# A change to a kernel

A Trainium2 kernel in raw Bass. Each change is traced through the code before it is run; then its result is given, and at the end why.

## The inputs

From the reference program:

~~~python
kernel_name = 'mk_seq_postln_d1_jaxref_r8_0e5d3e'
~~~

The reference program's inputs, by name, type and shape:

~~~text
L0_attn_x: float32 [4, 512, 128]
L0_attn_wq: float32 [128, 128]
L0_attn_wk: float32 [128, 128]
L0_attn_wv: float32 [128, 128]
L0_attn_wgq: float32 [128, 64]
L0_attn_wgk: float32 [128, 64]
L0_attn_wgv: float32 [128, 64]
L0_attn_r_out_w: float32 [64, 128]
L0_attn_gate_local_w: float32 [16, 8]
L0_attn_gate_remote_w: float32 [16, 8]
L0_attn_w_out: float32 [128, 128]
L0_ffn_W1: float32 [8, 128, 512]
L0_ffn_b1: float32 [8, 512]
L0_ffn_W2: float32 [8, 512, 128]
L0_ffn_b2: float32 [8, 128]
~~~

## The kernel

This version passes the check below. Parts that the changes do not touch are left out, as marked.

~~~python
from contextlib import ExitStack
import concourse.bass as bass
from concourse import mybir
ALU = mybir.AluOpType
ACT = mybir.ActivationFunctionType
AX = mybir.AxisListType
F32 = mybir.dt.float32
BF16 = mybir.dt.bfloat16
I32 = mybir.dt.int32
U32 = mybir.dt.uint32
P = 128
NEG = -1.0e30
ROUND = 12582912.0
def bass_windowed_latent_attention_hash_moe(
    nc, x, wq, wk, wv, wgq, wgk, wgv, r_out_w, gate_l, gate_r, w_out, W1, b1, W2, b2, out, seg,
):
    NB, S, D = x.shape
    H, HD = gate_l.shape
    LD = wgq.shape[1]
    LH = LD // HD
    W = 32
    NL = 64
    CH = S // NL
    LB = P // CH
    GO = 2 * P
    VG = W * 2 + 2 * 16
    E, _, F = W1.shape
    FC = F // P
    KT_ = S // P
    T = NB * KT_
    BLK = P // W
    HP = H // 2
    LP = LH // 2
    PW = 2 * HD + 2
    SCALE = float(HD) ** -0.5
    EPS = 1e-5
    SEG = seg.shape[0] // E
    XW = D + 1
    EARLY = T - KT_
    FULL = (EARLY * P - E * (P - 1) + P - 1) // P
    HEAD = FULL - 1
    WR = 3
    TS = 40
    GT = P // TS
    TT = -(-E // GT)
    LAST = (T * P + E * (P - TS - 1)) // P
    NT2 = LAST - FULL
    ENTRIES = NT2 + 1
    SLOTS = LAST + 1
    ORDER = [1, 2, 3, 0, 4, 5, 6, 7]
    with ExitStack() as ctx:
        def sb(name, shape, dt=F32):
            return ctx.enter_context(nc.sbuf_tensor(name, shape, dt))
        def bank(name, dt=F32):
            return ctx.enter_context(nc.psum_tensor(name, [P, 512], dt))
        def sem(name):
            return ctx.enter_context(nc.semaphore(name))
# ... lines 58 to 66 left out
        half = sb("half", [P, 2])
# ... lines 68 to 75 left out
        KT = sb("KT", [P, 2, S])
        QT = sb("QT", [P, 2, S])
# ... lines 78 to 80 left out
        GQT = sb("GQT", [P, 2, S])
# ... lines 82 to 107 left out
        before = sb("before", [P, P], BF16)
# ... lines 109 to 123 left out
        Z = E
# ... lines 125 to 152 left out
        w1f = sb("w1f", [P, WR, 2, F])
        w1a, w1b, w2a, w2b = (sb(n, [P, F]) for n in ("w1a", "w1b", "w2a", "w2b"))
        xs = sb("xs", [P, D])
        xsT = sb("xsT", [P, P])
        ha = sb("ha", [P, FC, P])
        hb = sb("hb", [P, FC, P])
        hc = sb("hc", [P, FC, P])
        xb = sb("xb", [P, D])
# ... lines 161 to 164 left out
        rstd2 = sb("rstd2", [P, FULL])
        yo = sb("yo", [P, FULL, D])
        idx = sb("idx", [P, 1], U32)
        xt = sb("xt", [P, TT, XW])
        xTt = sb("xTt", [P, E, TS])
        ysT = sb("ysT", [P, E, TS])
        y2t = sb("y2t", [P, TT, D])
        st2t = sb("st2t", [P, TT, 6])
        mv2t = sb("mv2t", [P, TT, 2])
        rstd2t = sb("rstd2t", [P, TT])
        yot = sb("yot", [P, TT, D])
        bS = [ctx.enter_context(nc.psum_tensor(f"bS{j}", [P, 1024], F32)) for j in range(2)]
        own = [bS[j][:].rearrange("p (z c) -> p z c", c=256)[:, 0:4:3, :] for j in range(2)]
        bT = bank("bT")
        bV = bank("bV")
        bJ = bank("bJ")
        bL = bank("bL")
        rT, rM, aT, wO = (bL[:, i * P:(i + 1) * P] for i in range(4))
        bA, bB, bX, bY = bS[0][:, 0:512], bS[0][:, 512:1024], bS[1][:, 0:512], bV
        slot_sum = [bS[1][:, 512:1024], bV, bT]
        slot_turn = [bJ, bT, bS[1][:, 512:1024]]
        slot_back = [bJ, bL, bJ]
        slot_hidden = [(ha, bA), (hb, bB), (hc, bX)]
        x_in = [sem(f"x_in{b}") for b in range(NB)]
        wk_in, wq_in, wgq_in, wg_in, wv_in, wo_in, g_in = (
            sem(n) for n in ("wk_in", "wq_in", "wgq_in", "wg_in", "wv_in", "wo_in", "g_in"))
        gmat_ok = sem("gmat_ok")
        ident_ok = sem("ident_ok")
        spare_ok = sem("spare_ok")
        heads_ok = sem("heads_ok")
        masks_ok = sem("masks_ok")
        vconst_ok = sem("vconst_ok")
        pj_ready = sem("pj_ready")
        pj_free = sem("pj_free")
        kx_done = sem("kx_done")
        gk_done = sem("gk_done")
        gv_done = sem("gv_done")
# ... lines 202 to 244 left out
        w1b_ok = sem("w1b_ok")
        tail_in = [sem(f"tail_in{t}") for t in range(TT)]
        tail_up = sem("tail_up")
        tail_out = sem("tail_out")
        slot_up = sem("slot_up")
        slot_relu = sem("slot_relu")
# ... lines 251 to 259 left out
        tail_stored = sem("tail_stored")
        pad_ok = sem("pad_ok")
        padded = sem("padded")
        tails_ok = sem("tails_ok")
        table_ok = sem("table_ok")
        f_in = sem("f_in")
        b_in = sem("b_in")
        b2_in = sem("b2_in")
        b2_ok = sem("b2_ok")
        tile_in = sem("tile_in")
        kept = sem("kept")
        full_in = [sem(f"full_in{j}") for j in range(FULL)]
        xT_up = sem("xT_up")
        xT_out = sem("xT_out")
        up_a = sem("up_a")
        up_b = sem("up_b")
        relu = sem("relu")
        relu_b = sem("relu_b")
        down = sem("down")
        f_out = sem("f_out")
        biased = sem("biased")
        y_ok = sem("y_ok")
        bn1 = sem("bn1")
        bn2 = sem("bn2")
        yo_ok = sem("yo_ok")
        out_in = sem("out_in")
        rs_eps = sem("rs_eps")
        rs_ok = sem("rs_ok")
        rstd_ok = sem("rstd_ok")
        idx_ok = sem("idx_ok")
        chunks = [range(b * KT_, (b + 1) * KT_) for b in range(NB)]
        def behind_latent(t):
            b, k = divmod(t, KT_)
            return {0: [("xT", b + 1)], 1: [("Q", b + 1)]}.get(k, []) if b + 1 < NB else []
        def behind_remote(t):
            b, k = divmod(t, KT_)
            u = [("G", b + 1)] if k == 2 and b + 1 < NB else []
            if k == 1 and 2 <= b < NB:
                u.append(("R", b - 2))
            return u
        def behind_weighing(t):
            b, k = divmod(t, KT_)
            u = {0: [("K", b + 1)], 1: [("GQ", b + 1)]}.get(k, []) if b + 1 < NB else []
            if t == 2:
                u.append(("B", 0))
            return u
        def others(t):
            return behind_latent(t) + behind_remote(t) + behind_weighing(t)
# ... lines 308 to 310 left out
        for use in (first_uses + early_uses + [("V", 0)] + others(0)
                    + [u for t in range(1, T + 3) for u in [("R", NB - 2)] * (t == T - 1) + [("V", t)] * (t < T) + others(t)]):
            pj[use] = len(pj)
        early_bank = {("WT", 0): bS[0][:, 0:512], ("WG", 0): bS[0][:, 512:1024], ("K", 0): bT, ("Q", 0): bS[1][:, 0:512], ("GQ", 0): bV, ("G", 0): bL}
        block = ctx.enter_context(nc.Block())
        def load_table(eng, tab, entries, ready, most, least=0):
            eng.wait_ge(ready, 1)
            return [eng.value_load(tab[0:1, i:i + 1], min_val=least, max_val=most) for i in entries]
        rows1, experts1 = table1[:, 0, :], table1[:, 1, :]
        def load_bound(eng):
            return load_table(eng, bound_table, [0], table_ok, LAST, FULL + 1)[0]
        def entry_of(k):
            return nc.s_assert_within(k - FULL, 0, NT2 - 1,
                                      skip_runtime_bounds_check_because="the loop ends at the table's last entry")
        def first_expert(eng, name):
            kept_expert = eng.alloc_register(name)
            eng.reg_mov(kept_expert, load_table(eng, table[:, 0, :], [1], table_ok, E - 1)[0])
            return kept_expert
        def load_next(eng, k):
            at = entry_of(k)
            return eng.value_load(table[0:1, bass.ds(at, 1), 2:3].rearrange("a n c -> a (n c)"),
                                  min_val=0, max_val=E - 1)
        def groups_of(t):
            return range(t * GT, min((t + 1) * GT, E))
        def expand(eng, dst, src, mask, n):
            return eng.tensor_tensor(
                dst, src.unsqueeze(1).to_broadcast([src.shape[0], n, src.shape[1]]),
                mask.unsqueeze(2).to_broadcast([src.shape[0], n, src.shape[1]]), ALU.mult)
        @block.sync
        def _(sp):
            xr = x.rearrange("b (k p) d -> b p k d", p=P)
            def load_x(b):
                sp.dma_start(x_tok[:, b * KT_:(b + 1) * KT_, :], xr[b]).then_inc(x_in[b], 16)
# ... lines 344 to 368 left out
            def load_full_weights(j):
                if j >= WR:
                    sp.wait_ge(up_b, j - WR + 1)
                for s in range(2):
                    sp.dma_start(w1f[:, j % WR, s, :].unsqueeze(1),
                                 W1[bass.ds((experts[j] + s) % E, 1)].rearrange("e p f -> p e f")).then_inc(w1f_in[j % WR], 16)
# ... lines 375 to 390 left out
            def load_tile(k, row):
                sp.wait_ge(kept, k * 16)
                sp.wait_ge(xT_up, k)
                sp.dma_start(xs[:], seg[bass.ds(row, P), 0:D]).then_inc(tile_in, 16)
                sp.dma_start(xrow[:, bass.ds(k * XW, XW)], seg[bass.ds(row, P), :]).then_inc(kept, 16)
# ... lines 396 to 415 left out
        def _(pool):
            count = [0]
            def link(ins):
                count[0] += 1
                ins.then_inc(pool_step, 1)
                pool.wait_ge(pool_step, count[0])
            def keep(v, base, pattern, mult, fill=0.0):
                link(nc.gpsimd.affine_select(out=v, in_=v, compare_op=ALU.is_ge, fill=fill, base=base,
                                             pattern=pattern, channel_multiplier=mult))
# ... lines 425 to 444 left out
            def latent_constants():
                link(nc.gpsimd.memset(headmask[:], 1.0 / CH))
                keep(headmask[:], 0, [[-LB, LH], [0, HD]], 1)
                keep(headmask[:], LB - 1, [[LB, LH], [0, HD]], -1)
            def negated_identity():
                link(nc.gpsimd.memset(minus[:], 0.0))
                nc.gpsimd.affine_select(out=minus[:], in_=minus[:], compare_op=ALU.not_equal, fill=-1.0, base=0,
                                        pattern=[[-1, P]], channel_multiplier=1).then_inc(minus_ok, 1)
            def latent_counts():
                link(nc.gpsimd.tensor_scalar(
                    GVx[:, :, :, :, 2 * HD:].rearrange("p q m a c -> p (q m) a c"),
                    headmask[:].rearrange("p (a c d) -> p a c d", c=2, d=HD)[:, :, :, 0].unsqueeze(1).to_broadcast(
                        [P, 2 * KT_, LP, 2]), float(CH), None, ALU.mult))
# ... lines 458 to 477 left out
            def slot_shares():
                link(nc.gpsimd.memset(share[:], 0.0))
                for i, first in enumerate((0, 1, 1 - E)):
                    ins = nc.gpsimd.affine_select(out=share[:], in_=share[:], compare_op=ALU.not_equal, fill=1.0,
                                                  base=first, pattern=[[1, E], [0, TS]], channel_multiplier=-1)
                    if i < 2:
                        link(ins)
                    else:
                        ins.then_inc(share_ok, 1)
            def gate_columns():
                pool.wait_ge(g_in, 32)
                for q in range(2):
                    nc.gpsimd.tensor_scalar(gmat[:, q * H:(q + 1) * H], blk16[:], gcol[:, q:q + 1], None,
                                            ALU.mult).then_inc(gmat_ok, 1)
            def expand_k(t):
                b, k = divmod(t, KT_)
                if k == 0:
                    pool.wait_ge(pj_free, pj[("K", b)] + 1)
                expand(nc.gpsimd, Kx[:, b % 2, :, W + k * P:W + (k + 1) * P], KT[:, b % 2, k * P:(k + 1) * P],
                       slot4[:], 4).then_inc(kx_done, 1)
# ... lines 498 to 513 left out
            def layernorm(t):
                q = t % 2
                pool.wait_ge(stats, t + 1)
                link(nc.gpsimd.tensor_scalar(rstd[:, q, :], mv[:, q, 1:2], EPS, None, ALU.add))
                ins = nc.gpsimd.tensor_tensor(rstd[:, q, :], rstd[:, q, :], half[:, 0:1], ALU.pow)
                if t == T - 1:
                    ins.then_inc(rstd_ok, 1)
                    return
                link(ins)
                nc.gpsimd.tensor_scalar(x1[:, t, 0:D], y[:, q, :], mv[:, q, 0:1], rstd[:, q, :],
                                        ALU.subtract, ALU.mult).then_inc(ln_done, 1)
            def scatter(c, rows, done):
                pool.wait_ge(placed, c + 1)
                if c == 0:
                    pool.wait_ge(padded, 16)
                for t in rows:
                    pool.wait_ge(ln_done, t + 1)
                    nc.gpsimd.indirect_dma_start(seg, bass.IndirectOffsetOnAxis(ap=pos[:, t:t + 1], axis=0),
                                                 x1[:, t, :], None).then_inc(done, 16)
            latent_constants()
            gate_columns()
# ... lines 535 to 564 left out
            def deviation(k):
                s = min(k, FULL - 1) if isinstance(k, int) else FULL - 1
                pool.wait_ge(bn2, k + 1)
                nc.gpsimd.tensor_tensor(rstd2[:, s:s + 1], mv2[:, s, 1:2], half[:, 1:2], ALU.add).then_inc(rs_eps, 1)
                pool.wait_ge(rs_eps, k + 1)
                nc.gpsimd.tensor_tensor(rstd2[:, s:s + 1], rstd2[:, s:s + 1], half[:, 0:1], ALU.pow).then_inc(rs_ok, 1)
            def store(k, at):
                pool.wait_ge(out_in, k * 16)
                nc.gpsimd.tensor_copy(idx[:], at.bitcast(U32)).then_inc(idx_ok, 1)
                pool.wait_ge(table_ok, 1)
                pool.wait_ge(idx_ok, k + 1)
                pool.wait_ge(yo_ok, k + 1)
                nc.gpsimd.indirect_dma_start(
                    rows_out, bass.IndirectOffsetOnAxis(ap=idx[:], axis=0), yo[:, FULL - 1, :], None,
                    bounds_check=T * P - 1, oob_is_err=False).then_inc(out_in, 16)
            pool.sem_inc(idx_ok, HEAD)
            deviation(0)
            for j in range(HEAD):
# ... lines 583 to 586 left out
                nc.gpsimd.indirect_dma_start(
                    rows_out, bass.IndirectOffsetOnAxis(ap=xrow[:, j * XW + D:(j + 1) * XW].bitcast(U32), axis=0),
                    yo[:, j, :], None, bounds_check=T * P - 1, oob_is_err=False).then_inc(out_in, 16)
            deviation(HEAD)
            pool.wait_ge(full_in[HEAD], 16)
# ... lines 592 to 597 left out
            def tail_deviation(t):
                pool.wait_ge(tail_bn2, t + 1)
                n = len(groups_of(t)) * TS
                nc.gpsimd.tensor_tensor(rstd2t[0:n, t:t + 1], mv2t[0:n, t, 1:2], half[0:n, 1:2], ALU.add).then_inc(tail_eps, 1)
                pool.wait_ge(tail_eps, t + 1)
                nc.gpsimd.tensor_tensor(rstd2t[0:n, t:t + 1], rstd2t[0:n, t:t + 1], half[0:n, 0:1],
                                        ALU.pow).then_inc(tail_rs, 1)
            def tail_store(t):
                n = len(groups_of(t)) * TS
                pool.wait_ge(tail_in[t], 16 * len(groups_of(t)))
                pool.wait_ge(tail_yo, t + 1)
                nc.gpsimd.indirect_dma_start(
                    rows_out, bass.IndirectOffsetOnAxis(ap=xt[0:n, t, D:XW].bitcast(U32), axis=0), yot[0:n, t, :], None,
                    bounds_check=T * P - 1, oob_is_err=False).then_inc(tail_stored, 16)
# ... lines 612 to 619 left out
            pool.wait_ge(out_in, last * 16)
            pool.wait_ge(tail_stored, 16 * TT)
        @block.scalar
        def _(act):
# ... lines 624 to 669 left out
            def exp(t, j):
# ... lines 671 to 678 left out
                if j < 2:
                    nc.scalar.activation(Pr[:, t % 2, j, :].rearrange("p (z c) -> p z c", z=2), own[j], ACT.Exp,
                                         scale=SCALE).then_inc(exped[j], 1)
                else:
                    n = (k + 1) * P
                    nc.scalar.activation(Pr[:, t % 2, 2, 0:n], bS[0][:, 256:256 + n], ACT.Exp,
                                         scale=SCALE).then_inc(exped[2], 1)
            def turned_copy(t, j):
                u = 3 * t + j
                act.wait_ge(turned, u + 1)
                if t >= 1:
                    act.wait_ge(pv_done, u - 2)
                m = 4 if j < 2 else t % KT_ + 1
                nc.scalar.copy(PTs[:, j, 0:m, :],
                               bT[:, 0:m * P].rearrange("p (c q) -> p c q", c=m)).then_inc(turned_out, 1)
            act.wait_ge(ident_ok, 1)
            nc.scalar.activation(warm[:], ident[0:1, 0:1], ACT.Exp)
            act.wait_ge(vconst_ok, 1)
            for use in first_uses + early_uses:
                take(use)
            def relus(dst, src, k, sem_up, bias_of, n, begin=0):
                act.wait_ge(sem_up, k + 1)
                for c in range(begin, n):
                    nc.scalar.activation(dst[:, c, :], src[:, c * P:(c + 1) * P], ACT.Relu,
                                         bias=bias_of(c)).then_inc(relu, 1)
            def columns_copy(k):
                act.wait_ge(xT_up, k + 1)
                nc.scalar.copy(xsT[:], bX[:, 0:P]).then_inc(xT_out, 1)
            for t in range(T + 3):
                if t >= 3:
# ... lines 709 to 720 left out
                if t == T + 1:
                    for s in (w1a_ok, w1b_ok, w2a_ok, w2b_ok):
                        act.sem_inc(s, FULL + 1)
                    act.sem_inc(half_down, FULL)
                    experts = load_table(act, experts1, [0, 1], full_ok, E - 1)
                if 1 <= t <= T:
# ... lines 727 to 737 left out
            act.wait_ge(b1c_ok, 1)
            def bias_of(e):
                return lambda c: b1c[:, bass.ds(e * FC + c, 1)]
            def bias_at(e):
                return lambda c: b1c[:, e * FC + c:e * FC + c + 1]
            relus(ha, bA, 0, up_a, bias_of(experts[0]), FC)
            for j in range(FULL):
                if j + 1 < FULL:
                    columns_copy(j + 1)
                    relus(hb, bB, j, up_b, bias_of(experts[j] + 1), FC)
                    if j + 2 < FULL:
                        experts += load_table(act, experts1, [j + 2], full_ok, E - 1)
                    relus(ha, bA, j + 1, up_a, bias_of(experts[j + 1]), FC)
                    act.wait_ge(down, j + 1)
                    nc.scalar.copy(fsum[:, j, :], bY[:, 0:D]).then_inc(f_out, 1)
            relus(hb, bB, HEAD, up_b, bias_of(experts[HEAD] + 1), FC // 2)
            columns_copy(FULL)
            relus(hb, bB, HEAD, up_b, bias_of(experts[HEAD] + 1), FC, FC // 2)
            for t in range(TT):
                n = len(groups_of(t))
                act.wait_ge(tail_up, t + 1)
                nc.scalar.copy(xTt[:, t * GT:t * GT + n, :],
                               slot_turn[t][:, 0:n * TS].rearrange("p (g r) -> p g r", g=n)).then_inc(tail_out, 1)
            act.wait_ge(down, FULL)
            nc.scalar.copy(fsum[:, HEAD, :], bY[:, 0:D]).then_inc(f_out, 1)
            w1v = w1_s[:].rearrange("p e f -> p (e f)")
            w2v = w2_s[:].rearrange("p e c d -> p (e c d)")
            last = load_bound(act)
            act.wait_ge(f_in, 32 * (E + 1))
            kept_expert = first_expert(act, "act_expert")
            with act.Fori(FULL, last) as k:
                e = act.snap(kept_expert, min_val=0, max_val=E - 1)
                act.wait_ge(up_a, k + 1)
                act.wait_ge(full_ok, 1)
                for c in range(FC):
                    nc.scalar.activation(ha[:, c, :], bA[:, c * P:(c + 1) * P], ACT.Relu,
                                         bias=bias_of(e)(c)).then_inc(relu, 1)
                after = load_next(act, k)
                act.reg_mov(kept_expert, after)
                act.wait_ge(full_ok, 1)
                nc.scalar.copy(w1a[:], w1v[:, bass.ds(after * F, F)]).then_inc(w1a_ok, 1)
                act.wait_ge(up_b, k + 1)
                act.wait_ge(full_ok, 1)
                nc.scalar.copy(w1b[:], w1v[:, bass.ds(after * F + F, F)]).then_inc(w1b_ok, 1)
                act.wait_ge(half_down, k + 1)
                act.wait_ge(full_ok, 1)
                nc.scalar.copy(w2a[:], w2v[:, bass.ds(after * F, F)]).then_inc(w2a_ok, 1)
                act.wait_ge(down, k + 1)
                act.wait_ge(full_ok, 1)
                nc.scalar.copy(w2b[:], w2v[:, bass.ds(after * F + F, F)]).then_inc(w2b_ok, 1)
            for i, e in enumerate(ORDER):
                h, src = slot_hidden[i % 3]
                act.wait_ge(slot_up, i + 1)
                if i >= 3:
                    act.wait_ge(slot_down, i - 2)
                for c in range(FC):
                    nc.scalar.activation(h[:, c, 0:2 * TS], src[:, c * 2 * TS:(c + 1) * 2 * TS], ACT.Relu,
                                         bias=bias_at(e)(c)).then_inc(slot_relu, 1)
        @block.vector
        def _(dve):
            count = [0]
            def link(ins):
                count[0] += 1
                ins.then_inc(dve_step, 1)
                dve.wait_ge(dve_step, count[0])
# ... lines 803 to 822 left out
            def latent_masks(q):
                nc.vector.tensor_copy(GQT[LD:, q, :].rearrange("p (n c) -> p n c", c=CH),
                                      ident[LD:, LD:].unsqueeze(2).to_broadcast([LD, NL, CH])).then_inc(latent_ok, 1)
                nc.vector.tensor_copy(
                    GKx[LD:, q, :, :, :],
                    neg64[LD:, :].rearrange("p (m l) -> p m l", l=LB).unsqueeze(2).to_broadcast(
                        [LD, KT_, LH, LB])).then_inc(latent_ok, 1)
# ... lines 830 to 835 left out
            def pooled(b):
                dve.wait_ge(pj_free, pj[("xT", b)] + 1)
                link(nc.vector.tensor_reduce(xp[:, b % 2, :], xT[:, b % 2, W:].rearrange("p (n c) -> p n c", c=CH),
                                             AX.X, ALU.add))
                if b >= 1:
                    dve.wait_ge(pj_ready, pj[("G", b - 1)] + 1)
                nc.vector.tensor_copy(xph[:], xp[:, b % 2, :].rearrange("p (m l) -> p m l", l=LB).unsqueeze(2)
                                      .to_broadcast([P, KT_, LH, LB])).then_inc(xp_done, 1)
            def gates(t):
                dve.wait_ge(pj_free, pj[("V", t)] + 1)
                g = gat[:, t % KT_, :]
                link(nc.vector.tensor_scalar(g, gex[:, t % 2, :], 1.0, None, ALU.add))
                nc.vector.reciprocal(g, g).then_inc(gates_ok, 1)
            def largest(t, j):
# ... lines 850 to 854 left out
                if j < 2:
                    nc.vector.tensor_reduce(mx[:, j, :].rearrange("p (z h) -> p z h", z=2),
                                            own[j].rearrange("p z (h k) -> p z h k", h=4),
                                            AX.X, ALU.max).then_inc(maxed[j], 1)
                else:
                    n = (t % KT_ + 1) * P
                    nc.vector.tensor_reduce(mx[:, j, :],
                                            bS[0][:, 256:256 + n].rearrange("p (m h l) -> p h m l", h=LH, l=LB),
                                            AX.XY, ALU.max).then_inc(maxed[j], 1)
            def normalise(t):
# ... lines 865 to 879 left out
            def gate(t):
                q, b, k = t % 2, t // KT_, t % KT_
                dve.wait_ge(rem_up, t + 1)
                if t >= 1:
                    dve.wait_ge(attT_up, t)
                link(nc.vector.tensor_tensor(
                    att0[:].rearrange("p (h d) -> p h d", d=HD), rM.rearrange("p (h d) -> p h d", d=HD),
                    gat[:, k, H:].unsqueeze(2).to_broadcast([P, H, HD]), ALU.mult))
                nc.vector.tensor_tensor(att[:], att0[:], loc[:, q, :], ALU.add).then_inc(gated, 1)
            def residual(t):
                q = t % 2
                dve.wait_ge(proj_up, t + 1)
                if t >= 2:
                    dve.wait_ge(ln_done, t - 1)
                ins = nc.vector.tensor_tensor(y[:, q, :], wO, x_tok[:, t, :], ALU.add)
                ins.then_inc(summed, 1)
                dve.wait_ge(summed, t + 1)
                link(nc.vector.bn_stats(st[:, q, :], y[:, q, :]))
                nc.vector.bn_aggr(mv[:, q, :], st[:, q, :]).then_inc(stats, 1)
            def mark_rounded(c):
                m = len(chunks[c])
                dve.wait_ge(ln_done, chunks[c].stop)
                v = x1[:, chunks[c].start:chunks[c].stop, :]
                link(nc.vector.tensor_tensor(tsum[:, 0:m], v[:, :, 0], v[:, :, 1], ALU.add))
                link(nc.vector.tensor_scalar(near[:, 0:m], tsum[:, 0:m], ROUND, -ROUND, ALU.add, ALU.add))
                link(nc.vector.tensor_tensor(off[:, 0:m], near[:, 0:m], tsum[:, 0:m], ALU.subtract))
            def mark_truncated(c):
                m = len(chunks[c])
                nc.vector.tensor_scalar(over[:, 0:m], off[:, 0:m], 0.0, None, ALU.is_gt)
                link(nc.vector.tensor_scalar(frac[:, 0:m], off[:, 0:m], 0.0, None, ALU.not_equal))
                link(nc.vector.tensor_tensor(near[:, 0:m], near[:, 0:m], over[:, 0:m], ALU.subtract))
                link(nc.vector.scalar_tensor_tensor(frac[:, 0:m], tsum[:, 0:m], 0.0, frac[:, 0:m], ALU.is_lt, ALU.mult))
                link(nc.vector.tensor_tensor(near[:, 0:m], near[:, 0:m], frac[:, 0:m], ALU.add))
            def mark_group(c):
                m = len(chunks[c])
                link(nc.vector.tensor_scalar(off[:, 0:m], near[:, 0:m], 1.0 / E, 3.0 - 0.5 + 0.5 / E, ALU.mult, ALU.add))
                link(nc.vector.tensor_scalar(off[:, 0:m], off[:, 0:m], ROUND, -ROUND, ALU.add, ALU.add))
                link(nc.vector.scalar_tensor_tensor(near[:, 0:m], off[:, 0:m], -float(E), near[:, 0:m],
                                                    ALU.mult, ALU.add))
                nc.vector.tensor_tensor(onehot[:, 0:m, :], near[:, 0:m].unsqueeze(2).to_broadcast([P, m, E]),
                                        efl[:, E:2 * E].unsqueeze(1).to_broadcast([P, m, E]),
                                        ALU.is_equal).then_inc(marked, 1)
            def mark(c):
                mark_rounded(c)
                mark_truncated(c)
                mark_group(c)
# ... lines 926 to 940 left out
            def running(rows):
                src, dst, d = rows[0], rows[1], 1
                while d <= E:
                    link(nc.vector.tensor_tensor(dst[:, Z:], src[:, Z:], src[:, Z - d:Z + E + 1 - d], ALU.add))
                    src, dst, d = dst, (rows[2] if dst is rows[1] else rows[1]), 2 * d
                return src
            def full_tiles():
                dve.wait_ge(jrow_ok, 1)
                n, m = full[:, 0, :], full[:, 1, :]
                link(nc.vector.scalar_tensor_tensor(m[:, Z + 1:], nextrow[0:1, :], 1.0 / P, tile_scale[:, 0, :],
                                                    ALU.mult, ALU.add))
                link(nc.vector.tensor_scalar(n[:, Z + 1:], m[:, Z + 1:], ROUND, -ROUND, ALU.add, ALU.add))
                upto = running([n, m, full[:, 2, :]])
                link(nc.vector.tensor_scalar(upto[:, Z:], upto[:, Z:], float(FULL), None, ALU.min))
                return upto
            def take_tiles(upto):
                link(nc.vector.tensor_tensor(taken[:], upto[:, Z + 1:], upto[:, Z:Z + E], ALU.subtract))
            def spread(v, n):
                return v.unsqueeze(1).to_broadcast([1, n, E])
            def along(i, n):
                return jrow[:, i, 0:n].unsqueeze(2).to_broadcast([1, n, E])
            def full_rows(upto):
                n = FULL
                ends = spread(upto[:, Z + 1:], n)
                row, expert = found1[:, 0, :], found1[:, 1, :]
                link(nc.vector.tensor_tensor(reached[:, 0:n, :], ends, along(0, n), ALU.is_le))
                nc.vector.tensor_reduce(expert, reached[:, 0:n, 0:E - 1], AX.X, ALU.add)
                link(nc.vector.tensor_tensor(cover[:, 0:n, :], reached[:, 0:n, :], ends, ALU.mult))
                link(nc.vector.tensor_reduce(gone[:], cover[:, 0:n, :], AX.X, ALU.max))
                link(nc.vector.scalar_tensor_tensor(row, gone[:], -float(P), jrow[:, 1, 0:n], ALU.mult, ALU.add))
                link(nc.vector.scalar_tensor_tensor(row, expert, float(SEG), row, ALU.mult, ALU.add))
                nc.vector.tensor_copy(table1[:], found1[:]).then_inc(full_ok, 1)
            def count_tiles():
# ... lines 974 to 999 left out
                link(nc.vector.tensor_copy(table[:], found[:]))
                dve.sem_inc(table_ok, 1)
            pooled(0)
            dve.wait_ge(pj_free, pj[("K", 0)] + 1)
# ... lines 1004 to 1007 left out
            for t in range(T + 3):
# ... lines 1009 to 1025 left out
                if t < T:
                    largest(t, 1)
                    if k == 1 and b + 1 < NB:
                        pooled(b + 1)
                    if t == T - 1:
                        place(NB - 2)
                    gates(t)
                if 2 <= t < T + 2:
                    gate(t - 2)
                if k == 0 and 2 <= b < NB:
                    mark(b - 2)
                if k == 1 and 2 <= b < NB:
                    place(b - 2)
            q = (T - 1) % 2
# ... lines 1040 to 1049 left out
            def moments(k, s):
                dve.wait_ge(y_ok, k + 1)
                nc.vector.bn_stats(st2[:], y2[:, s, :]).then_inc(bn1, 1)
                dve.wait_ge(table_ok, 1)
                dve.wait_ge(bn1, k + 1)
                nc.vector.bn_aggr(mv2[:, s, :], st2[:]).then_inc(bn2, 1)
            def full_sum(j):
                dve.wait_ge(f_out, j + 1)
                nc.vector.tensor_tensor(ysum[:], fsum[:, j, :], b2f[:, bass.ds(experts[j] * D, D)],
                                        ALU.add).then_inc(biased, 1)
            def finish(s):
                nc.vector.tensor_scalar(yo[:, s, :], y2[:, s, :], mv2[:, s, 0:1], rstd2[:, s:s + 1],
                                        ALU.subtract, ALU.mult).then_inc(yo_ok, 1)
            def column_copy(k):
                dve.wait_ge(xT_up, k + 1)
                dve.wait_ge(up_b, k)
                nc.vector.tensor_copy(xsT[:], bX[:, 0:P]).then_inc(xT_out, 1)
            finished = 0
            for j in range(FULL):
                full_sum(j)
                dve.wait_ge(full_in[j], 16)
                dve.wait_ge(biased, j + 1)
                nc.vector.scalar_tensor_tensor(y2[:, j, :], ysum[:], 0.5, xrow[:, j * XW:j * XW + D], ALU.mult,
                                               ALU.add).then_inc(y_ok, 1)
                moments(j, j)
                for _ in range(j - 1 if j in (2, 3) else 0):
                    dve.wait_ge(rs_ok, finished + 1)
                    finish(finished)
                    finished += 1
            while finished < HEAD:
                dve.wait_ge(rs_ok, finished + 1)
                finish(finished)
                finished += 1
            dve.sem_inc(relu_b, FULL * FC)
            dve.sem_inc(xb_ok, FULL)
            last1 = load_table(dve, bound_table, [1], table_ok, LAST - 1, FULL)[0]
            kept_expert = first_expert(dve, "dve_expert")
            with dve.Fori(HEAD, last1) as last:
                k = last + 1
                e = dve.snap(kept_expert, min_val=0, max_val=E - 1)
                dve.wait_ge(up_b, k + 1)
                dve.wait_ge(down, k)
                for c in range(FC):
                    nc.vector.tensor_scalar(hb[:, c, :], bB[:, c * P:(c + 1) * P],
                                            b1c[:, bass.ds(e * FC + FC + c, 1)], 0.0, ALU.add, ALU.max).then_inc(relu_b, 1)
                column_copy(k + 1)
                dve.wait_ge(out_in, last * 16)
                dve.wait_ge(rs_ok, k)
                finish(FULL - 1)
                dve.wait_ge(kept, k * 16 + 16)
                dve.wait_ge(y_ok, k)
                nc.vector.scalar_tensor_tensor(xb[:], b2f[:, bass.ds(e * D, D)], 0.5, xrow[:, bass.ds(k * XW, D)],
                                               ALU.mult, ALU.add).then_inc(xb_ok, 1)
                dve.reg_mov(kept_expert, load_next(dve, k))
                dve.wait_ge(down, k + 1)
                dve.wait_ge(xb_ok, k + 1)
                nc.vector.scalar_tensor_tensor(y2[:, FULL - 1, :], bL[:, 0:D], 0.5, xb[:], ALU.mult,
                                               ALU.add).then_inc(y_ok, 1)
                moments(k, FULL - 1)
            dve.wait_ge(table_ok, 1)
            dve.wait_ge(out_in, last1 * 16)
            dve.wait_ge(rs_ok, last1 + 1)
            finish(FULL - 1)
            def tail_flatten(t):
                n = len(groups_of(t))
                dve.wait_ge(slot_down, max(ORDER.index((g + s) % E) for g in groups_of(t) for s in range(2)) + 1)
                nc.vector.tensor_copy(ysT[:, t * GT:t * GT + n, :],
                                      slot_sum[t][:, 0:n * TS].rearrange("p (g r) -> p g r", g=n)).then_inc(tail_flat, 1)
            def tail_moments(t):
                n = len(groups_of(t)) * TS
                dve.wait_ge(tail_in[t], 16 * len(groups_of(t)))
                dve.wait_ge(tail_back, t + 1)
                nc.vector.scalar_tensor_tensor(y2t[0:n, t, :], slot_back[t][0:n, 0:D], 0.5, xt[0:n, t, 0:D], ALU.mult,
                                               ALU.add).then_inc(tail_y, 1)
                dve.wait_ge(tail_y, t + 1)
                nc.vector.bn_stats(st2t[0:n, t, :], y2t[0:n, t, :]).then_inc(tail_bn1, 1)
                dve.wait_ge(tail_bn1, t + 1)
                nc.vector.bn_aggr(mv2t[0:n, t, :], st2t[0:n, t, :]).then_inc(tail_bn2, 1)
            def tail_finish(t):
                n = len(groups_of(t)) * TS
                dve.wait_ge(tail_rs, t + 1)
                nc.vector.tensor_scalar(yot[0:n, t, :], y2t[0:n, t, :], mv2t[0:n, t, 0:1], rstd2t[0:n, t:t + 1],
                                        ALU.subtract, ALU.mult).then_inc(tail_yo, 1)
# ... lines 1133 to 1142 left out
        def _(pe):
            mm = nc.tensor.matmul
            def half_heads(w, c):
                return w[:].rearrange("p (a c d) -> p a c d", c=2, d=HD)[:, :, c, :]
# ... lines 1147 to 1246 left out
            def score_latent(t):
# ... lines 1248 to 1256 left out
                for m in range(0, k + 1, 2):
                    n = min(2, k + 1 - m)
                    last = mm(bS[0][:, 256 + m * P:256 + (m + n) * P], GQT[:, b % 2, k * P:(k + 1) * P],
                              GKx[:, b % 2, m:m + n, :, :].rearrange("p m h l -> p (m h l)"),
                              start=True, stop=False, skip_group_check=True)
                last.then_inc(scores[2], 1)
            def take_off(t, j):
                if t == 0 and j == 2:
                    pe.wait_ge(minus_ok, 1)
                pe.wait_ge(maxed[j], t + 1)
                if j != 1:
                    pe.wait_ge(maxed[2 - j], t + 1)
                if j < 2:
                    for z in range(2):
                        last = mm(bS[j][:, z * 768:z * 768 + 256], minus[:],
                                  mx[:, j, 4 * z:4 * z + 4].unsqueeze(2).to_broadcast([P, 4, 2 * W]),
                                  start=False, stop=True, skip_group_check=True)
                else:
                    k = t % KT_
                    for m in range(0, k + 1, 2):
                        n = min(2, k + 1 - m)
                        last = mm(bS[0][:, 256 + m * P:256 + (m + n) * P], minus[:],
                                  mx[:, j, :].unsqueeze(1).unsqueeze(3).to_broadcast([P, n, LH, LB]),
                                  start=False, stop=True, skip_group_check=True)
                last.then_inc(shifted[j], 1)
            def turn(t, j):
                u = 3 * t + j
                pe.wait_ge(exped[j], t + 1)
                if u >= 1:
                    pe.wait_ge(turned_out, u)
                for c in range(4 if j < 2 else t % KT_ + 1):
                    last = nc.tensor.transpose(bT[:, c * P:(c + 1) * P], Pr[:, t % 2, j, c * P:(c + 1) * P], ident[:])
                last.then_inc(turned, 1)
            def weigh(t, j):
# ... lines 1291 to 1296 left out
                if j < 2:
                    for c in range(4):
                        a = 4 * j + c
                        for i in range(BLK):
                            last = mm(bV[i * W:(i + 1) * W, a * PW:(a + 1) * PW], PTs[:, j, c, i * W:(i + 1) * W],
                                      Vx[:, q, i, a, :], start=True, stop=True)
                else:
                    b, k = divmod(t, KT_)
                    if k == 0:
                        pe.wait_ge(gv_done, b + 1)
                    for c in range(k + 1):
                        for i in range(BLK):
                            last = mm(bV[i * W:(i + 1) * W, HP * PW:(HP + LP) * PW], PTs[:, j, c, i * W:(i + 1) * W],
                                      GVx[:, b % 2, c, :, :].rearrange("p a w -> p (a w)"), start=(c == 0),
                                      stop=(c == k), skip_group_check=True)
                last.then_inc(pv_done, 1)
            def keep_busy(n):
                for _ in range(n):
                    mm(bJ[:, 0:256], spare[:, 0:P], spare[:, 0:256], start=True, stop=True)
            def rank_last():
                n = NB - 1
                pe.wait_ge(marked, n + 1)
                pe.wait_ge(placed, n)
                oh = onehot[:].rearrange("p k e -> p (k e)")
                mm(bJ[:, 0:KT_ * E], before[:], oh, start=True, stop=False, skip_group_check=True)
                for i in range(1, KT_ + 1):
                    last = mm(bJ[:, i * E:(KT_ + 1) * E], ones[:], oh[:, 0:(KT_ + 1 - i) * E], start=False,
                              stop=(i == KT_), skip_group_check=True)
                last.then_inc(ranked, 1)
            def columns(k):
                if isinstance(k, int) and k < FULL:
                    pe.wait_ge(full_in[k], 16)
                    if k >= 1:
                        pe.wait_ge(xT_out, k)
                    nc.tensor.transpose(bX[:, 0:P], xrow[:, k * XW:k * XW + D], ident[:]).then_inc(xT_up, 1)
                else:
                    pe.wait_ge(tile_in, k * 16 + 16)
                    pe.wait_ge(xT_out, k)
                    nc.tensor.transpose(bX[:, 0:P], xs[:], ident[:]).then_inc(xT_up, 1)
            def up(bank_of, k, w, done):
                pe.wait_ge(xT_out, k + 1)
                for c in range(FC):
                    last = mm(bank_of(c)[:, c * P:(c + 1) * P], w[:, c * P:(c + 1) * P], xsT[:], start=True, stop=True)
                last.then_inc(done, 1)
            w2f = w2_s[:].rearrange("p e c d -> p (e c d)")
            def up_full(j, s):
                if s == 0:
                    pe.wait_ge(w1f_in[j % WR], 32 * (j // WR + 1))
                up(lambda c: bB if s else bA, j, w1f[:, j % WR, s, :], up_b if s else up_a)
            def down_full(j, s):
                if s == 0 and j >= 1:
                    pe.wait_ge(f_out, j)
                h = hb if s else ha
                for c in range(FC):
                    pe.wait_ge(relu, (2 * j + s) * FC + c + 1)
                    last = mm(bY[:, 0:D], h[:, c, :], w2f[:, bass.ds((experts[j] + s) * F + c * P, P)],
                              start=(s == 0 and c == 0), stop=(s == 1 and c == FC - 1))
                if s:
                    last.then_inc(down, 1)
            pe.wait_ge(spare_ok, 1)
            for _ in range(7):
# ... lines 1358 to 1364 left out
            for t in range(T + 3):
# ... lines 1366 to 1396 left out
                if t >= T:
                    keep_busy((4 if t == T else 6) if t < T + 2 else 0)
                if 2 <= t < T + 2:
                    pe.wait_ge(normed, t - 1)
# ... lines 1401 to 1425 left out
            def more_experts(js):
                experts.extend(load_table(pe, experts1, js, full_ok, E - 1))
# ... lines 1428 to 1431 left out
            for j in range(FULL):
# ... lines 1433 to 1435 left out
                if j + 1 < FULL:
                    up_full(j + 1, 0)
                else:
                    columns(FULL)
                if j + 2 < FULL:
                    more_experts([j + 2])
                down_full(j, 1)
                if j == 0:
                    rank_last()
                if j + 1 < FULL:
                    up_full(j + 1, 1)
                if j == FULL - 2:
                    last = load_bound(pe)
            for t in range(TT):
                n = len(groups_of(t)) * TS
                pe.wait_ge(tail_in[t], 16 * len(groups_of(t)))
                nc.tensor.transpose(slot_turn[t][:, 0:n], xt[0:n, t, 0:D], ident[0:n, 0:n]).then_inc(tail_up, 1)
            pe.wait_ge(summed, T)
            pe.wait_ge(first_in, 64)
            with pe.Fori(FULL, last) as k:
                pe.wait_ge(w1a_ok, k + 1)
                up(lambda c: bA, k, w1a, up_a)
                pe.wait_ge(w1b_ok, k + 1)
                up(lambda c: bB, k, w1b, up_b)
                pe.wait_ge(y_ok, k)
                pe.wait_ge(w2a_ok, k + 1)
                by_act = k * FC + FULL * FC
                for c in range(FC):
                    pe.wait_ge(relu, by_act + c + 1)
                    i = mm(bL[:, 0:D], ha[:, c, :], w2a[:, c * P:(c + 1) * P], start=(c == 0), stop=False)
                i.then_inc(half_down, 1)
                columns(k + 1)
                pe.wait_ge(w2b_ok, k + 1)
                for c in range(FC):
                    pe.wait_ge(relu_b, k * FC + c + 1)
                    i = mm(bL[:, 0:D], hb[:, c, :], w2b[:, c * P:(c + 1) * P], start=False, stop=(c == FC - 1))
                i.then_inc(down, 1)
            HF = P // 2
            def slot_pass_up(i):
                e = ORDER[i]
                dst = slot_hidden[i % 3][1]
                if i >= 3:
                    pe.wait_ge(slot_relu, FC * (i - 2))
                if e == 0:
                    cols = xTt[:, 0:E:E - 1, :]
                else:
                    cols = xTt[:, e - 1:e + 1, :].rearrange("p g r -> p (g r)")
                for c in range(FC):
                    for h in range(2):
                        to = dst[h * HF:(h + 1) * HF, c * 2 * TS:(c + 1) * 2 * TS]
                        last_up = mm(to.rearrange("p (g r) -> p g r", g=2) if e == 0 else to,
                                     w1_s[:, e, c * P + h * HF:c * P + (h + 1) * HF], cols, start=True, stop=True)
                last_up.then_inc(slot_up, 1)
            def slot_pass_down(i):
                e = ORDER[i]
                hid = slot_hidden[i % 3][0]
                groups = (0, E - 1) if e == 0 else (e - 1, e)
                parts = [(groups[0], 0), (groups[1], 1)] if e % GT == 0 else [(groups[0], 0)]
                for c in range(FC):
                    pe.wait_ge(slot_relu, FC * i + c + 1)
                    for g, q in parts:
                        n = TS if len(parts) == 2 else 2 * TS
                        at = (g % GT) * TS
                        for h in range(2):
# ... lines 1500 to 1503 left out
            def slot_biases(t):
                gs = groups_of(t)
                mm(slot_sum[t][:, 0:len(gs) * TS], b2q[:],
                   share[:, gs.start:gs.stop, :].rearrange("p g r -> p (g r)"), start=True, stop=False,
                   skip_group_check=True)
            def turn_back(t):
                n = len(groups_of(t)) * TS
                pe.wait_ge(tail_flat, t + 1)
                if t == 1:
                    pe.wait_ge(y_ok, last)
                if t == 2:
                    pe.wait_ge(tail_y, 1)
                nc.tensor.transpose(slot_back[t][0:n, 0:D],
                                    ysT[:, t * GT:t * GT + len(groups_of(t)), :].rearrange("p g r -> p (g r)"),
                                    ident[:]).then_inc(tail_back, 1)
            pe.wait_ge(b2q_in, 16)
            pe.wait_ge(share_ok, 1)
            pe.wait_ge(f_out, FULL)
            pe.wait_ge(tail_out, TT)
            for t in range(TT):
                slot_biases(t)
            pe.wait_ge(xT_out, last + 1)
            back = 0
            for i in range(E + 2):
                if i < E:
                    slot_pass_up(i)
                if i >= 2:
                    slot_pass_down(i - 2)
                while back < TT and i - 3 >= max(ORDER.index((g + s) % E) for g in groups_of(back) for s in range(2)):
                    turn_back(back)
                    back += 1
            while back < TT:
                turn_back(back)
                back += 1
_INS = ["L0_attn_x", "L0_attn_wq", "L0_attn_wk", "L0_attn_wv", "L0_attn_wgq", "L0_attn_wgk", "L0_attn_wgv",
        "L0_attn_r_out_w", "L0_attn_gate_local_w", "L0_attn_gate_remote_w", "L0_attn_w_out",
        "L0_ffn_W1", "L0_ffn_b1", "L0_ffn_W2", "L0_ffn_b2"]
def kernel(**inputs):
# ... lines 1542 to 1547 left out
    for name in _INS:
        a = _np.ascontiguousarray(inputs[name])
        arrays[f"in_{name}"] = a
        args.append(nc.dram_tensor(f"in_{name}", a.shape, _mybir.dt.from_np(a.dtype), kind="ExternalInput").ap())
    shape = inputs["L0_attn_x"].shape
    args.append(nc.dram_tensor("out0", shape, F32, kind="ExternalOutput").ap())
    n = shape[0] * shape[1]
    experts = inputs["L0_ffn_W1"].shape[0]
    args.append(nc.dram_tensor("groups", (experts * (n + P), P + 1), F32, kind="Internal").ap())
# ... lines 1557 to 1560 left out
~~~

## The check

Each version is built for the chip and then run in the instruction-level simulator with its race detector on. The run must end, and the outputs must be finite and agree with the reference within bounds. A version can fail by a data race, a semaphore race, a deadlock, NaN or inf, wrong values, a read of memory that it has not written, or a refusal by the build. The simulator fills memory that was never written with NaN and refuses most reads of bytes that still belong to an earlier tile.

## Change 1, to the kernel above

~~~diff
--- before.py
+++ after.py
@@ -275,6 +275,7 @@
         up_b = sem("up_b")
         relu = sem("relu")
         relu_b = sem("relu_b")
+        relu_first = sem("relu_first")
         down = sem("down")
         f_out = sem("f_out")
         biased = sem("biased")
@@ -765,6 +766,7 @@
             last = load_bound(act)
             act.wait_ge(f_in, 32 * (E + 1))
             kept_expert = first_expert(act, "act_expert")
+            act.sem_inc(relu_first, FULL)
             with act.Fori(FULL, last) as k:
                 e = act.snap(kept_expert, min_val=0, max_val=E - 1)
                 act.wait_ge(up_a, k + 1)
@@ -778,6 +780,7 @@
                 nc.scalar.copy(w1a[:], w1v[:, bass.ds(after * F, F)]).then_inc(w1a_ok, 1)
                 act.wait_ge(up_b, k + 1)
                 act.wait_ge(full_ok, 1)
+                nc.scalar.activation(hb[:, 0, :], bB[:, 0:P], ACT.Relu, bias=bias_of(e + 1)(0)).then_inc(relu_first, 1)
                 nc.scalar.copy(w1b[:], w1v[:, bass.ds(after * F + F, F)]).then_inc(w1b_ok, 1)
                 act.wait_ge(half_down, k + 1)
                 act.wait_ge(full_ok, 1)
@@ -1080,7 +1083,7 @@
                 dve.wait_ge(rs_ok, finished + 1)
                 finish(finished)
                 finished += 1
-            dve.sem_inc(relu_b, FULL * FC)
+            dve.sem_inc(relu_b, FULL * (FC - 1))
             dve.sem_inc(xb_ok, FULL)
             last1 = load_table(dve, bound_table, [1], table_ok, LAST - 1, FULL)[0]
             kept_expert = first_expert(dve, "dve_expert")
@@ -1089,7 +1092,7 @@
                 e = dve.snap(kept_expert, min_val=0, max_val=E - 1)
                 dve.wait_ge(up_b, k + 1)
                 dve.wait_ge(down, k)
-                for c in range(FC):
+                for c in range(1, FC):
                     nc.vector.tensor_scalar(hb[:, c, :], bB[:, c * P:(c + 1) * P],
                                             b1c[:, bass.ds(e * FC + FC + c, 1)], 0.0, ALU.add, ALU.max).then_inc(relu_b, 1)
                 column_copy(k + 1)
@@ -1467,7 +1470,10 @@
                 columns(k + 1)
                 pe.wait_ge(w2b_ok, k + 1)
                 for c in range(FC):
-                    pe.wait_ge(relu_b, k * FC + c + 1)
+                    if c == 0:
+                        pe.wait_ge(relu_first, k + 1)
+                    else:
+                        pe.wait_ge(relu_b, k * (FC - 1) + c)
                     i = mm(bL[:, 0:D], hb[:, c, :], w2b[:, c * P:(c + 1) * P], start=False, stop=(c == FC - 1))
                 i.then_inc(down, 1)
             HF = P // 2
~~~

### Trace

1. The diff, hunk by hunk.
- Hunk 1 adds semaphore `relu_first`.
- Hunk 2 adds `act.sem_inc(relu_first, FULL)` before the ScalarE loop.
- Hunk 3 adds a ScalarE Relu from `bB[:, 0:P]` into `hb[:, 0, :]`, after `up_b >= k + 1`, which increments `relu_first`.
- Hunk 4 lowers the `relu_b` pre-increment from `FULL * FC` to `FULL * (FC - 1)`.
- Hunk 5 starts the VectorE chunk loop at 1.
- Hunk 6 makes the PE wait on `relu_first` for chunk 0 and on `relu_b` for the rest.

2. Do the counts meet? `relu_first` is FULL before the loop. Trip k = FULL needs FULL+1, which its one activation gives. Trip FULL+3 needs FULL+4 after four activations, and the last trip, k = last-1, needs `last`. For `relu_b`, with FC = 4 as an example, the start is 3·FULL. Trip FULL waits for 3·FULL+1, +2 and +3, matched by three VectorE increments. Trip FULL+1 starts at 3·(FULL+1). Each semaphore has one issuing engine, so no other source can fill a wait.

3. Is there a cycle? ScalarE waits for `up_b`, which the PE raises before it needs `relu_first`. That PE step needs `w1b_ok >= k + 1`, and the value starts at FULL+1, then grows after each trip's copy. The new activation waits for nothing issued later. In the same trip, `half_down` needs only `relu` and `w2a_ok`. No cycle appears.

4. Is the bias the right one? `e` is snapped from `kept_expert` at the top, and `act.reg_mov(kept_expert, after)` now comes before its last use. The snapped value is what protects it: only a value built straight from the register goes stale. `bias_of(e + 1)(0)` is column (e+1)·FC, equal to the old `e * FC + FC + 0`. At e = E-1 it is E·FC, which VectorE already addressed. `act.wait_ge(b1c_ok, 1)` comes before this read. The operands suit ScalarE: PSUM source, SBUF destination, a one-column bias. Relu after the bias equals the old add then max with 0.

5. Can `hb[:, 0, :]` be overwritten while the PE reads the previous tile? Trip k-1 on ScalarE ends after `act.wait_ge(down, k + 1)` with its own k, so `down >= k` holds on entering trip k. The first trip has `act.wait_ge(down, FULL)` ahead. The chunk is therefore free. The new value is ready for the PE through `relu_first`, attached to the producing activation. VectorE chunks 1 to FC-1 are disjoint bytes in `hb`.

6. Can the PE refill `bB` too early? In trip k it waits for `relu_first >= k + 1` and every `relu_b` before the down matmuls finish being issued. Its next `up` into `bB` follows those waits, so PE writes are ordered after both readers.

7. Are the two readers ordered with each other? `bB` is `bS[0][:, 512:1024]`: 512 fp32, exactly one 2 KiB bank, on all 128 partitions. ScalarE reads columns 0:128 after `act.wait_ge(up_b, k + 1)`. VectorE reads 128:512 after `dve.wait_ge(up_b, k + 1)` and `dve.wait_ge(down, k)`, the latter already true from the previous trip. Neither waits for the other's semaphore: VectorE never waits on `relu_first`, `w1b_ok` or `w2b_ok`, and ScalarE never waits on `relu_b`. At k = FULL both are released by one PE increment, and so at each later trip. The Trainium skill's PSUM page says two engines on the same bank and quadrant at once collide, reads against reads included and disjoint columns too; readers get wrong data and an error is raised.

8. Might the ScalarE queue keep them apart in time? ScalarE first does FC Relus on `bA` and the copy into `w1a`; VectorE may be late because of the preceding `moments`. That is timing, not an edge: either may reach `bB` while the other is there. The former loop had ScalarE on `bA` and VectorE on `bB`, the two different banks of `bS[0]`, and the slot phase likewise puts `slot_hidden` and `slot_sum` in different banks. The change breaks this separation.

9. Remaining places: `xsT`, `w1b` and `bX` keep their writers and waits. Space grows by one semaphore only.

10. Weighing. Counts, registers and buffer reuse close. What stays open is the ScalarE read against the VectorE read of bank `bB`, with no order in any loop trip. The forecast is a PSUM bank conflict at k = FULL; the doubt is whether the detector counts two reads with disjoint columns.

Verdict before the run: it fails with a data race (chance of passing: 32 in 100).

### Result

The version failed with a data race.

~~~text
PsumBankConflict: PSUM bank conflict (core 0): DVE READ(bS0) and the earlier Activation READ(bS0) both use PSUM bank 1, partitions 0-31, and nothing orders them: the earlier instruction is Activation instruction #269 and engine DVE is only synchronized with Activation instructions through #263.
Prior Instruction I-1947 : ACT Activation out=[dt.float32@hb_set:[[512, 128], [1, 128]]] in=[dt.float32@bS0_set+512:[[1024, 128], [1, 128]], dt.float32@b1c_set:R[Activation_tmp_1945][[36, 128], [1, 1]], 1, 0] func=ActivationFunctionType.Relu  update:S[relu_first]++1
Current Instruction I-3002 : DVE TensorScalarPtr out=[dt.float32@hb_set+128:[[512, 128], [1, 128]]] in=[dt.float32@bS0_set+640:[[1024, 128], [1, 128]], dt.float32@b1c_set:R[DVE_tmp_3009][[36, 128], [1, 1]], 0] op0=AluOpType.add reverse0=False op1=AluOpType.max reverse1=False apply_transpose=False is_tensor_scalar_addr=False is_scalar_tensor_tensor=False is_tensor_tensor_scan=False negate_second_output=False  update:S[relu_b]++1
Prior Instruction Traceback:
  File
~~~

## Trying a fix

Step 7 found it: Activation #269 reads `bS0` offset 512 (chunk 0), DVE reads offset 640 (chunk 1), both bank 1; DVE knows Activation only through #263. VectorE must wait for `relu_first >= k + 1`, the completion of ScalarE's read, before its first chunk.

~~~diff
--- before.py
+++ after.py
@@ -1093,4 +1093,5 @@
                 dve.wait_ge(up_b, k + 1)
                 dve.wait_ge(down, k)
+                dve.wait_ge(relu_first, k + 1)
                 for c in range(1, FC):
                     nc.vector.tensor_scalar(hb[:, c, :], bB[:, c * P:(c + 1) * P],
~~~

The wait orders each VectorE read of `bB` after ScalarE's. The next ScalarE read already follows `up_b`, which the PE raises only after the `relu_b` waits. The count starts at FULL and gains one per trip, so k + 1 is met. ScalarE reaches its activation without this trip's VectorE work, so no cycle appears. The remaining risk is a fault elsewhere that the first stop hid, perhaps in a left-out line; it weighs little. Chance of passing: 90 in 100.

The patched version passed the check.

The pass confirms that one `relu_first` wait before VectorE's chunks is order enough; the patched version was not run on a chip. It cures the fault and keeps ScalarE's share of the work. It gives up the overlap of chunk 0's Relu with VectorE's chunks in a trip. The edge could instead run the other way, with ScalarE waiting for `relu_b >= (k + 1) * (FC - 1)`; no run tested that.

## Why change 1 failed

The rule comes from the Trainium skill's PSUM page and from the checker: two engines may not use one bank and quadrant at once, even for reads at disjoint columns. Before the change, ScalarE read `bA` and VectorE read `bB` in this loop, so separate banks protected them. On a chip, overlapping reads by these two engines were measured to raise `PSUM_COLLISION` and return wrong data. This kernel on a chip: not run.

The trace in hindsight. Step 7 decided it, by placing both readers in one bank behind the same `up_b` increment with no edge between them; step 8 rightly refused timing as an order. The result settles step 10's doubt: two reads at disjoint columns are counted.

Step 3 is false in "`half_down` needs only `relu` and `w2a_ok`": the PE also passes `pe.wait_ge(y_ok, k)` first, which the preceding VectorE tile meets, so no cycle follows. The counts in step 2 recompute correctly: FULL+1 on the first trip, and 3·FULL+1 to 3·FULL+3 with FC = 4. In the patched version VectorE waits for the same `relu_first` count as the PE. That the VectorE loop ends level with the others rests on the two values in `bound_table`, and the lines that write them are left out.

To carry over. When part of an engine's PSUM work moves to another engine, check whether both engines now touch one bank and quadrant with no wait that orders one access after the other, since disjoint columns and read-only access do not make that safe.
